# A change to a kernel

A Trainium2 kernel in raw Bass. Each change is traced through the code before it is run; then its result is given, and at the end why.

## The inputs

From the reference program:

~~~python
kernel_name = 'mk_sandwich_d1_jaxref_r8_1535c7'
~~~

The reference program's inputs, by name, type and shape:

~~~text
L0_attn_x: float32 [4, 512, 256]
L0_attn_q_project: float32 [2048, 256]
L0_attn_k_project: float32 [512, 256]
L0_attn_v_project: float32 [512, 256]
L0_attn_q_bias: float32 [2048]
L0_attn_k_bias: float32 [512]
L0_attn_v_bias: float32 [512]
L0_attn_o_project: float32 [256, 2048]
L0_attn_ln_weight: float32 [256]
L0_ffn_ln1_w: float32 [256]
L0_ffn_wq: float32 [256, 2048]
L0_ffn_wk: float32 [256, 512]
L0_ffn_wv: float32 [256, 512]
L0_ffn_wo: float32 [2048, 256]
L0_ffn_ln2_w: float32 [256]
L0_ffn_gate_w: float32 [256, 8]
L0_ffn_w1: float32 [8, 256, 1024]
L0_ffn_w2: float32 [8, 1024, 256]
L0_ffn_w3: float32 [8, 256, 1024]
~~~

## The kernel

This version passes the check below. Parts that the changes do not touch are left out, as marked.

~~~python
from contextlib import ExitStack
import concourse.bass as bass
from concourse import mybir
F32 = mybir.dt.float32
F32R = mybir.dt.float32r
BF16 = mybir.dt.bfloat16
I32 = mybir.dt.int32
U32 = mybir.dt.uint32
ALU = mybir.AluOpType
ACT = mybir.ActivationFunctionType
AX_X = mybir.AxisListType.X
P = 128
B, S, H = 4, 512, 256
T = B * S
TILES = T // P
KT = H // P
QT = S // P
G = 4
QROWS = 512
QTILES = QROWS // P
WROWS = QROWS + 2 * P
PROJ = WROWS // P
T_K, T_V = QTILES, QTILES + 1
STEPS = B * G
D1, D2 = 128, 64
E, F = 8, 1024
FT = F // P
TB = T // 512
LN_EPS = 1e-5
# ... lines 30 to 38 stand in the diff
            wb_in, ob_in, ln_in, gate_in, w1_in, w2_in, w3_in, out):
    with ExitStack() as ctx:
        def sb(name, shape, dt=F32, stack=ctx):
            return stack.enter_context(nc.sbuf_tensor(name, shape, dt))
        def sem(name):
            return ctx.enter_context(nc.semaphore(name))
        bank = [ctx.enter_context(nc.psum_tensor(f"bank{i}", [P, 512], F32)) for i in range(8)]
        score_bank, turn_bank, o_bank, x_bank = bank[0:4], bank[4:6], bank[6], bank[7]
# ... lines 47 to 52 stand in the diff
        causal = sb("causal", [P, P])
        identity_b = sb("identity_b", [P, P], BF16)
        causal_b = sb("causal_b", [P, P], BF16)
        iota_i = sb("iota_i", [P, TILES, E], I32)
        iota_e = sb("iota_e", [P, TILES, E])
        ln_w = sb("ln_w", [P, 3, KT])
        gate_w = sb("gate_w", [P, KT, E])
        stats = sb("stats", [P, TILES, 6])
        mv = sb("mv", [P, TILES, 2])
        square = sb("square", [P, TILES])
        root = sb("root", [P, TILES])
        inv1 = sb("inv1", [P, TILES])
        inv2 = sb("inv2", [P, TILES])
        scale = sb("scale", [P, TILES])
# ... lines 67 to 73 left out
        pick = sb("pick", [P, TILES, E])
        combine = sb("combine", [P, TILES, E])
# ... lines 76 to 95 stand in the diff
        negmax = sb("negmax", [P, N_PROB], stack=both)
# ... lines 97 to 104 stand in the diff
        w3_odd = sb("w3_odd", [P, KT, F])
        w2_odd = sb("w2_odd", [P, FT, H])
        gated = sb("gated", [P, N_GATED, S])
        rectified = sb("rectified", [P, 2, S])
# ... lines 109 to 113 left out
        acc_cleared = sem("acc_cleared")
# ... lines 115 to 127 left out
        down_done = sem("down_done")
        expert_added = sem("expert_added")
# ... lines 130 to 163 stand in the diff
            x_v = x_in.rearrange("(i p) h -> p i h", p=P)
            sp.dma_start(x[:, :, :], x_v).then_inc(x_loaded, 16)
            sp.dma_start(ln_w[:, :, :], ln_in).then_inc(tables_loaded, 16)
            sp.dma_start(bias[:, :, :], ba_in).then_inc(tables_loaded, 16)
            sp.dma_start(cosT[:, :], cos_in).then_inc(tables_loaded, 16)
# ... lines 169 to 176 stand in the diff
            def load_expert(e, par):
                sp.dma_start(w1_sb[par][:, :, :], w1_in[bass.ds(e * H, H), :]
                             .rearrange("(k p) n -> p k n", p=P)).then_inc(weights_loaded[par], 16)
                sp.dma_start(w3_sb[par][:, :, :], w3_in[bass.ds(e * H, H), :]
                             .rearrange("(k p) n -> p k n", p=P)).then_inc(weights_loaded[par], 16)
                sp.dma_start(w2_sb[par][:, :, :], w2_in[bass.ds(e * F, F), :]
                             .rearrange("(k p) n -> p k n", p=P)).then_inc(weights_loaded[par], 16)
            for ph in phases:
# ... lines 185 to 202 stand in the diff
                    sp.wait_ge(down_done, DOWN0 + FT * TB * (2 * pair + par + 1))
                    load_expert(2 * pair + par + 2, par)
            sp.wait_ge(out_ready, 1)
            sp.dma_start(out.rearrange("(i p) h -> p i h", p=P), x[:, :, :]).then_inc(stored, 16)
            sp.wait_ge(stored, 16)
        @block.gpsimd
        def _(pool):
            pool.memset(identity[:, :], 0.0).then_inc(acc_cleared, 1)
            pool.memset(causal[:, :], 0.0).then_inc(acc_cleared, 1)
            pool.wait_ge(acc_cleared, 2)
            pool.affine_select(out=identity[:, :], in_=identity[:, :], compare_op=ALU.not_equal, fill=1.0,
                               base=0, pattern=[[-1, P]], channel_multiplier=1).then_inc(consts_ready, 1)
            pool.affine_select(out=causal[:, :], in_=causal[:, :], compare_op=ALU.is_ge, fill=MASKED,
                               base=0, pattern=[[-1, P]], channel_multiplier=1).then_inc(consts_ready, 1)
            pool.iota(iota_i[:, :, :], pattern=[[0, TILES], [1, E]], base=0, channel_multiplier=0)\
                .then_inc(consts_ready, 1)
            pool.memset(acc[:, :, :], 0.0).then_inc(acc_cleared, 1)
            pool.wait_ge(consts_ready, 3)
# ... lines 221 to 237 stand in the diff
                for b in range(B):
                    pe.wait_ge(rows_ready, B * norm + b + 1)
                    for k in range(KT):
                        for i in range(QT):
                            mm = pe.transpose(bank[KT * b + k][:, i * P:(i + 1) * P],
                                              htok[:, QT * b + i, k * P:(k + 1) * P], identity[:, :])
                        mm.then_inc(rows_turned, 1)
# ... lines 245 to 266 stand in the diff
                    if u % ph.group == 0:
                        pe.wait_ge(c["q_ready"], QTILES * s + u // ph.group + 1)
                    if u == 0:
# ... lines 270 to 280 stand in the diff
                    q = u % QT
                    pe.wait_ge(c["norm_ready"], s * ph.units + u + 1)
                    pe.wait_ge(c["pt_ready"], s * ph.units + u + 1)
                    for k in range(q + 1):
# ... lines 285 to 345 stand in the diff
                turn_rows(ph.number)
                attention(ph)
            turn_rows(2)
            for i in range(TILES):
                for k in range(KT):
                    mm = pe.matmul(logit_bank[:, i * E:(i + 1) * E], hT[:, k, i * P:(i + 1) * P], gate_w[:, k, :],
                                   start=(k == 0), stop=(k == KT - 1))
            mm.then_inc(logits_ready, 1)
            pe.sem_inc(down_done, DOWN0)
            def expert_step(m, tb, par):
                def up(f):
                    pe.wait_ge(gated_ready, FT * m + f + 1)
                    for dst, w in ((up_bank[f % 2], w1_sb[par]), (lin_bank[f % 2], w3_sb[par])):
                        for k in range(KT):
                            mm = pe.matmul(dst[:, :], w[:, k, f * P:(f + 1) * P], hT[:, k, bass.ds(tb * 512, 512)],
                                           start=(k == 0), stop=(k == KT - 1))
                    mm.then_inc(up_ready, 1)
                def down(f):
# ... lines 364 to 366 left out
                    for q in range(QT):
                        mm = pe.matmul(down_bank[q // 2][:, (q % 2) * H:(q % 2 + 1) * H],
# ... lines 369 to 377 left out
            with pe.Fori(0, E // 2) as pair:
                for par in range(2):
                    with pe.Fori(0, TB) as tb:
                        pe.wait_ge(weights_loaded[par], 48 * (pair + 1))
                        expert_step((2 * pair + par) * TB + tb, tb, par)
        @block.scalar
        def _(act):
# ... lines 385 to 389 left out
            def take_rows(norm):
                if norm == 0:
                    act.wait_ge(tables_loaded, 5 * 16)
                for b in range(B):
                    for k in range(KT):
                        act.wait_ge(rows_turned, B * KT * norm + KT * b + k + 1)
                        act.activation(hT[:, k, b * S:(b + 1) * S], bank[KT * b + k][:, :], ACT.Copy,
                                       scale=ln_w[:, norm, k:k + 1]).then_inc(hT_ready, 1)
            def attention(ph):
# ... lines 399 to 442 stand in the diff
                    act.wait_ge(c["max_ready"], s * ph.units + u + 1)
                    act.wait_ge(c["pt_psum_ready"], s * ph.units + u + 1)
                    act.activation(probs[:, i, 0:w], score_bank[u % N_SCORE][:, 0:w], ACT.Exp,
                                   bias=negmax[:, i:i + 1], accum_out=rowsum[:, i:i + 1])\
                        .then_inc(c["probs_ready"], 1)
                def take_turned(s, u):
                    q = u % QT
                    j = u // ph.group
                    i = 0 if ph.first else u // QT % 2
                    act.wait_ge(c["pt_psum_ready"], PTPSUM0 + s * ph.units + u + 1)
                    if u % ph.group == 0:
                        act.wait_ge(c["o_psum_ready"], QTILES * s + j + 1)
# ... lines 455 to 475 stand in the diff
            attention(phases[0])
            for _ in range(3):
                root_of_square()
            take_rows(1)
            attention(phases[1])
# ... lines 481 to 492 left out
        def _(dve):
# ... lines 494 to 514 left out
            def scaled(dst, src, factor, sum_sem=None):
                for i in range(TILES):
                    ins = dve.tensor_scalar(dst[:, i, :], src[:, i, :], factor[:, i:i + 1], shift[:, i:i + 1],
                                            ALU.mult, ALU.add)
                    if sum_sem is not None and i % QT == QT - 1:
                        ins.then_inc(sum_sem, 1)
                if sum_sem is None:
                    link(ins)
            def times(dst, src, factor):
                for i in range(TILES):
                    ins = dve.tensor_scalar(dst[:, i, :], src[:, i, :], factor[:, i:i + 1], None, ALU.mult)
                    if i % QT == QT - 1:
                        ins.then_inc(rows_ready, 1)
            def norm_of_norm(eps):
# ... lines 529 to 531 left out
                link(dve.tensor_tensor(scale[:, :], scale[:, :], var, ALU.mult))
                inverse_root(inv2, scale[:, :], eps)
            def add_norm_of_acc():
# ... lines 535 to 537 left out
                scaled(acc, acc, inv1)
# ... lines 539 to 584 stand in the diff
                    dve.tensor_reduce(negmax[:, i:i + 1], score_bank[u % N_SCORE][:, 0:(u % QT + 1) * P], AX_X,
                                      ALU.max, negate=True).then_inc(c["max_ready"], 1)
                def normalise(s, u):
                    i = u % N_PROB
                    w = (u % QT + 1) * P
                    dve.wait_ge(c["probs_ready"], PROBS0 + s * ph.units + u + 1)
                    dve.reciprocal(rinv[:, i:i + 1], rowsum[:, i:i + 1]).then_inc(c["rinv_ready"], 1)
                    dve.wait_ge(c["rinv_ready"], s * ph.units + u + 1)
                    dve.tensor_scalar(probs[:, i, 0:w], probs[:, i, 0:w], rinv[:, i:i + 1], None, ALU.mult)\
# ... lines 594 to 626 stand in the diff
            minus_mean_times(scale)
            scaled(htok, x, scale, rows_ready)
            dve.wait_ge(acc_cleared, 3)
            attention(phases[0])
# ... lines 631 to 641 left out
            dve.sem_inc(gated_ready, GATED0)
            dve.sem_inc(expert_added, ADDED0)
# ... lines 644 to 712 left out
        "wa_in": np.concatenate([tiles("L0_attn_q_project", QROWS), tiles("L0_attn_k_project", P),
                                 tiles("L0_attn_v_project", P)], axis=2).reshape(G * H, WROWS),
# ... lines 715 to 735 left out
~~~

## The check

Each version is built for the chip and then run in the instruction-level simulator with its race detector on. The run must end, and the outputs must be finite and agree with the reference within bounds. A version can fail by a data race, a semaphore race, a deadlock, NaN or inf, wrong values, a read of memory that it has not written, or a refusal by the build. The simulator fills memory that was never written with NaN and refuses most reads of bytes that still belong to an earlier tile. The race detector takes semaphore waits and drains, with what follows from them, as order. Queue order serves between TensorE's matmuls and transposes, except in the row-tile case below; on another engine it does not order a compute instruction's write after an earlier compute instruction's read, whatever the distance. It also counts as data races, when nothing orders them, two engines on one PSUM bank and 32-partition quadrant, reads included; two matmuls from different row tiles of one tiling mode into one bank and quadrant; and two Pool instructions in which different Q7 cores both read or both write the same 16 partitions, the cores being counted from each operand's start partition. A wait on an engine's compute instruction covers its earlier compute instructions. Most reads of SBUF or PSUM bytes last written under another tensor's name are refused, padding included.

## Change 1, to the kernel above

~~~diff
--- before.py
+++ after.py
@@ -30,9 +30,10 @@
 RMS_A_EPS = 1e-6
 RMS_B_EPS = 1e-5
 MASKED = -1e30
-LAG = 3
+LAG = 4
+VALUES_LAG = 2
 N_SCORE = 4
-N_PROB = 4
+N_PROB = 8
 N_TURN = 2
 N_GATED = 4
 def program(nc, x_in, cos_in, sin_in, wa_in, ba_in, oa_in,
@@ -47,6 +48,10 @@
         up_bank, lin_bank, down_bank, logit_bank = bank[0:2], bank[2:4], bank[4:6], bank[6]
         x = sb("x", [P, TILES, H])
         acc = sb("acc", [P, TILES, H])
+        second_keys = ExitStack()
+        k_hi = sb("k_hi", [P, 2, 2, S], F32R, stack=second_keys)
+        k_lo = sb("k_lo", [P, 2, 2, S], F32R, stack=second_keys)
+        second_keys.close()
         htok = sb("htok", [P, TILES, H])
         hT = sb("hT", [P, KT, T])
         identity = sb("identity", [P, P])
@@ -76,20 +81,20 @@
         both, first_only, second_only = ExitStack(), ExitStack(), ExitStack()
         cosT = sb("cosT", [P, S], stack=first_only)
         sinT = sb("sinT", [P, S], stack=first_only)
-        unroped = sb("unroped", [P, 2, S], stack=first_only)
         times_cos = sb("times_cos", [P, 2, S], stack=first_only)
         times_sin = sb("times_sin", [P, 2, S], stack=first_only)
         qT = sb("qT", [P, QTILES, S], stack=first_only)
+        kT = sb("kT", [P, 2, S], stack=first_only)
         first_only.close()
         w1_even = sb("w1_even", [P, KT, F])
         w3_even = sb("w3_even", [P, KT, F])
         w2_even = sb("w2_even", [P, FT, H])
         bias = sb("bias", [P, G, PROJ], stack=both)
-        w_qkv = sb("w_qkv", [P, KT, WROWS], stack=both)
+        w_qkv = sb("w_qkv", [P, 2, KT, WROWS], stack=both)
         w_o = sb("w_o", [P, QTILES, H], stack=both)
-        kT = sb("kT", [P, S], stack=both)
+        projected = sb("projected", [P, 2, S], stack=both)
         vT = sb("vT", [P, S], stack=both)
-        v = sb("v", [P, QT, P], stack=both)
+        v = sb("v", [P, 2, QT, P], stack=both)
         probs = sb("probs", [P, N_PROB, S], stack=both)
         probsT = sb("probsT", [P, 2, 2, QT, S], stack=both)
         oT = sb("oT", [P, QTILES, S], stack=both)
@@ -97,8 +102,6 @@
         rowsum = sb("rowsum", [P, N_PROB], stack=both)
         rinv = sb("rinv", [P, N_PROB], stack=both)
         q_hl = sb("q_hl", [P, 2 * QTILES, S], F32R, stack=second_only)
-        k_hi = sb("k_hi", [P, 2, S], F32R, stack=second_only)
-        k_lo = sb("k_lo", [P, 2, S], F32R, stack=second_only)
         second_only.close()
         both.close()
         w1_odd = sb("w1_odd", [P, KT, F])
@@ -130,34 +133,94 @@
         stored = sem("stored")
         out_ready = sem("out_ready")
         def attention_sems(tag):
-            names = ["w_loaded", "wo_loaded", "proj_psum_ready", "proj_evacuated", "cos_ready", "sin_ready",
-                     "q_ready", "k_ready", "q_high", "k_high", "v_psum_ready", "v_ready", "scores_ready",
-                     "max_ready", "probs_ready", "rinv_ready", "norm_ready", "pt_psum_ready", "pt_ready",
-                     "o_psum_ready", "oT_ready", "y_psum_ready", "y_added"]
+            names = ["w_loaded", "wo_loaded", "proj_psum_ready", "x_bank_empty", "cos_ready", "sin_ready",
+                     "high_ready", "q_ready", "k_ready", "v_psum_ready", "scores_ready", "max_ready", "probs_ready",
+                     "rinv_ready", "norm_ready", "pt_psum_ready", "pt_ready", "o_psum_ready", "o_bank_empty",
+                     "y_psum_ready"]
             return {n: sem(f"{n}_{tag}") for n in names}
         class Phase:
-            def __init__(self, number, head, w_dram, o_dram):
+            def __init__(self, number, head, w_dram, o_dram, slots):
                 self.number = number
                 self.first = number == 0
                 self.sems = attention_sems("ab"[number])
                 self.units = QROWS // head * QT
                 self.group = self.units // QTILES
                 self.w_dram, self.o_dram = w_dram, o_dram
-        phases = [Phase(0, D1, wa_in, oa_in), Phase(1, D2, wb_in, ob_in)]
+                self.slots = {u: list(ev) for u, ev in slots.items()}
+                for j in range(QTILES):
+                    u = (j + 1) * self.group - 1 + LAG + VALUES_LAG
+                    self.slots.setdefault(u % self.units, []).append(("values", j, -(u // self.units)))
+            def events(self, u, kind):
+                return [e for e in self.slots.get(u, []) if kinds[kind](e)]
+            def before(self, of, event, kind):
+                n = 0
+                for u in range(self.units):
+                    for e in self.slots.get(u, []):
+                        if e == event:
+                            return n
+                        n += kinds[kind](e) and e[2] in of
+                raise ValueError(event)
+            def per_step(self, of, kind):
+                return sum(kinds[kind](e) and e[2] in of for ev in self.slots.values() for e in ev)
+            def number_of(self, s, event, kind):
+                start = PROLOGUE[kind]
+                if isinstance(s, int) and s == 0:
+                    return start + self.before((0, 1), event, kind)
+                if isinstance(s, int) and s == STEPS - 1:
+                    of = (-1, 0)
+                elif isinstance(s, int) and s == STEPS:
+                    of = (-1,)
+                else:
+                    of = (-1, 0, 1)
+                full = self.per_step((-1, 0, 1), kind)
+                start += self.per_step((0, 1), kind)
+                if isinstance(s, int) and s == STEPS:
+                    return (start + full * (STEPS - 2) + self.per_step((-1, 0), kind)
+                            + self.before(of, event, kind))
+                return full * (s - 1) + start + self.before(of, event, kind)
+            def parity_of(self, s, parity, event):
+                return self.number_of(s if isinstance(s, int) else 2 - parity, event, "rotate") % 2
+            def two_before(self, s, event):
+                row = [e for u in sorted(self.slots) for e in self.events(u, "rotate")]
+                n = row.index(event)
+                _, t, d = row[n - 2]
+                d -= n < 2
+                return ("k_ready", s + d + 1) if t == T_K else ("q_ready", QTILES * (s + d) + t + 1)
+        kinds = {
+            "x": lambda e: e[0] in ("project", "output"),
+            "o": lambda e: e[0] in ("values", "turn_v"),
+            "project": lambda e: e[0] == "project",
+            "rotate": lambda e: e[0] == "project" and e[1] != T_V,
+        }
+        FIRST_TILES = (0, 1, 2, T_K, T_V)
+        PROLOGUE = {"x": 5, "o": 1, "project": 5, "rotate": 4}
+        phases = [
+            Phase(0, D1, wa_in, oa_in, {
+                0: [("project", 3, 0)], 2: [("project", T_K, 1)], 4: [("project", 0, 1)], 7: [("output", 0, -1)],
+                8: [("output", 1, -1)], 10: [("project", 1, 1)], 12: [("project", 2, 1)], 14: [("project", T_V, 1)],
+                15: [("turn_v", 0, 1)]}),
+            Phase(1, D2, wb_in, ob_in, {
+                0: [("project", 3, 0)], 2: [("project", T_K, 1)], 7: [("output", 0, -1)], 9: [("output", 1, -1)],
+                11: [("project", 0, 1)], 16: [("project", 1, 1)], 24: [("project", 2, 1)],
+                27: [("project", T_V, 1)], 31: [("turn_v", 0, 1)]}),
+        ]
         PROBS0, PTPSUM0, PT0, OPSUM0 = N_SCORE, N_PROB, N_TURN, 2
         GATED0, DOWN0 = 2, N_GATED
-        Y0, ADDED0 = 1, 1
-        def steps(eng, body):
-            with eng.Fori(0, STEPS - 1) as s:
-                body(s, False)
-            body(STEPS - 1, True)
-        def projection_slot(ph, u):
-            if u >= ph.units:
-                return 3 + u - ph.units
-            return u // ph.group if u % ph.group == ph.group - 1 and u // ph.group < 3 else None
-        def values_slot(ph, u):
-            n = u - LAG
-            return n // ph.group if n >= 0 and n % ph.group == ph.group - 1 else None
+        ADDED0 = 1
+        def steps(eng, slot, ph):
+            def step(s, parity, of, upto=ph.units):
+                for u in range(upto):
+                    slot(s, parity, u, of)
+            step(0, 0, (0, 1))
+            with eng.Fori(0, (STEPS - 2) // 2) as pair:
+                step(2 * pair + 1, 1, (-1, 0, 1))
+                step(2 * pair + 2, 0, (-1, 0, 1))
+            step(STEPS - 1, 1, (-1, 0))
+            step(STEPS, 0, (-1,), max(u for u, ev in ph.slots.items() if any(e[2] == -1 for e in ev)) + 1)
+        def unit_at(ph, s, u, back, of):
+            if u >= back:
+                return (s, u - back) if 0 in of else None
+            return (s - 1, ph.units + u - back) if -1 in of else None
         block = ctx.enter_context(nc.Block())
         @block.sync
         def _(sp):
@@ -169,8 +232,9 @@
             sp.dma_start(sinT[:, :], sin_in).then_inc(tables_loaded, 16)
             sp.dma_start(gate_w[:, :, :], gate_in.rearrange("(k p) e -> p k e", p=P)).then_inc(tables_loaded, 16)
             def load_w(ph, s):
-                sp.dma_start(w_qkv[:, :, :], ph.w_dram[bass.ds((s % G) * H, H), :]
-                             .rearrange("(k p) n -> p k n", p=P)).then_inc(ph.sems["w_loaded"], 16)
+                sp.dma_start(w_qkv[:, bass.ds(s % 2, 1), :, :].rearrange("p a k n -> p (a k) n"),
+                             ph.w_dram[bass.ds((s % G) * H, H), :].rearrange("(k p) n -> p k n", p=P))\
+                    .then_inc(ph.sems["w_loaded"], 16)
             def load_wo(ph, s):
                 sp.dma_start(w_o[:, :, :], ph.o_dram[bass.ds((s % G) * QROWS, QROWS), :]
                              .rearrange("(k p) n -> p k n", p=P)).then_inc(ph.sems["wo_loaded"], 16)
@@ -185,18 +249,21 @@
                 c = ph.sems
                 load_w(ph, 0)
                 load_wo(ph, 0)
+                load_w(ph, 1)
                 if not ph.first:
                     load_expert(0, 0)
-                sp.wait_ge(c["proj_psum_ready"], PROJ)
-                load_w(ph, 1)
-                with sp.Fori(0, STEPS - 2) as s:
-                    sp.wait_ge(c["proj_psum_ready"], PROJ * (s + 2))
+                last_tile = ("project", 3, 0)
+                sp.wait_ge(c["proj_psum_ready"], ph.number_of(0, last_tile, "project") + 1)
+                load_w(ph, 2)
+                with sp.Fori(1, STEPS - 2) as s:
+                    sp.wait_ge(c["proj_psum_ready"], ph.number_of(s, last_tile, "project") + 1)
                     load_w(ph, s + 2)
-                    sp.wait_ge(c["y_psum_ready"], 2 * (s + 1))
-                    load_wo(ph, s + 1)
-                sp.wait_ge(c["y_psum_ready"], 2 * (STEPS - 1))
-                load_wo(ph, STEPS - 1)
-                sp.wait_ge(c["y_added"], Y0 + 2 * STEPS)
+                    sp.wait_ge(c["y_psum_ready"], 2 * s)
+                    load_wo(ph, s)
+                for s in (STEPS - 2, STEPS - 1):
+                    sp.wait_ge(c["y_psum_ready"], 2 * s)
+                    load_wo(ph, s)
+                sp.wait_ge(c["x_bank_empty"], ph.number_of(STEPS, ("output", 1, -1), "x") + 1)
             load_expert(1, 1)
             with sp.Fori(0, E // 2 - 1) as pair:
                 for par in range(2):
@@ -221,17 +288,53 @@
             pool.tensor_copy(identity_b[:, :], identity[:, :]).then_inc(small_ready, 1)
             pool.tensor_copy(causal_b[:, :], causal[:, :]).then_inc(small_ready, 1)
             pool.tensor_copy(iota_e[:, :, :], iota_i[:, :, :]).then_inc(small_ready, 1)
-            c = phases[0].sems
             pool.wait_ge(tables_loaded, 5 * 16)
-            def times_cosine(sp_, t):
-                pool.wait_ge(c["proj_evacuated"], PROJ * sp_ + t + 1)
-                pool.tensor_tensor(times_cos[:, t % 2, :], unroped[:, t % 2, :], cosT[:, :], ALU.mult)\
-                    .then_inc(c["cos_ready"], 1)
-            for t in range(T_K + 1):
-                times_cosine(0, t)
-            with pool.Fori(1, STEPS) as s:
-                for t in range(T_K + 1):
-                    times_cosine(s, t)
+            def attention(ph):
+                c = ph.sems
+                def take_projected(sp_, t, parity, i, x_number, number):
+                    pool.wait_ge(c["x_bank_empty"], x_number + 1)
+                    if ph.first:
+                        pool.tensor_tensor(times_cos[:, i, :], projected[:, i, :], cosT[:, :], ALU.mult)\
+                            .then_inc(c["cos_ready"], 1)
+                        return
+                    high_seen = number + 1
+                    if t < T_K:
+                        if not (isinstance(sp_, int) and sp_ == 0):
+                            pool.wait_ge(c["scores_ready"], (sp_ - 1) * ph.units + (t + 1) * ph.group)
+                        halves = (slice(0, D2), slice(D2, P))
+                        for n in range(2):
+                            ins = pool.tensor_copy(q_hl[halves[n], 2 * t + n, :], projected[halves[n], i, :])
+                        ins.then_inc(c["high_ready"], 1)
+                        pool.wait_ge(c["high_ready"], high_seen)
+                        for n in range(2):
+                            ins = pool.tensor_tensor(q_hl[halves[1 - n], 2 * t + n, :], projected[halves[n], i, :],
+                                                     q_hl[halves[n], 2 * t + n, :].bitcast(F32), ALU.subtract)
+                        ins.then_inc(c["q_ready"], 1)
+                        return
+                    buf = parity
+                    for kv in range(2):
+                        rows = slice(kv * D2, (kv + 1) * D2)
+                        for half in range(2):
+                            ins = pool.tensor_copy(k_hi[half * D2:(half + 1) * D2, buf, kv, :], projected[rows, i, :])
+                    ins.then_inc(c["high_ready"], 1)
+                    pool.wait_ge(c["high_ready"], high_seen)
+                    for kv in range(2):
+                        rows = slice(kv * D2, (kv + 1) * D2)
+                        for half in range(2):
+                            ins = pool.tensor_tensor(k_lo[half * D2:(half + 1) * D2, buf, kv, :],
+                                                     projected[rows, i, :], k_hi[rows, buf, kv, :].bitcast(F32),
+                                                     ALU.subtract)
+                    ins.then_inc(c["k_ready"], 1)
+                for n, t in enumerate(FIRST_TILES[:-1]):
+                    take_projected(0, t, 0, n % 2, n, n)
+                def slot(s, parity, u, of):
+                    for e in ph.events(u, "rotate"):
+                        if e[2] in of:
+                            take_projected(s + e[2], e[1], (parity + e[2]) % 2, ph.parity_of(s, parity, e),
+                                           ph.number_of(s, e, "x"), ph.number_of(s, e, "rotate"))
+                steps(pool, slot, ph)
+            attention(phases[0])
+            attention(phases[1])
         @block.tensor
         def _(pe):
             def turn_rows(norm):
@@ -245,22 +348,24 @@
                 pe.wait_ge(hT_ready, B * KT * (norm + 1))
             def attention(ph):
                 c = ph.sems
-                def project(sp_, t):
-                    if t == 0:
+                def project(sp_, t, parity, x_number):
+                    if x_number is not None:
+                        pe.wait_ge(c["x_bank_empty"], x_number)
+                    if t == T_K or (isinstance(sp_, int) and sp_ == 0):
                         pe.wait_ge(c["w_loaded"], 16 * (sp_ + 1))
-                    else:
-                        pe.wait_ge(c["proj_evacuated"], PROJ * sp_ + t)
                     b = sp_ // G
                     for k in range(KT):
-                        mm = pe.matmul(x_bank[:, :], w_qkv[:, k, t * P:(t + 1) * P],
+                        mm = pe.matmul(x_bank[:, :], w_qkv[:, parity, k, t * P:(t + 1) * P],
                                        hT[:, k, bass.ds(b * S, S)], start=(k == 0), stop=(k == KT - 1))
                     mm.then_inc(c["proj_psum_ready"], 1)
-                def turn_v(sp_):
-                    pe.wait_ge(c["proj_evacuated"], PROJ * (sp_ + 1))
+                def turn_v(x_number, o_number):
+                    pe.wait_ge(c["x_bank_empty"], x_number + 1)
+                    if o_number is not None:
+                        pe.wait_ge(c["o_bank_empty"], o_number)
                     for i in range(QT):
                         mm = pe.transpose(o_bank[:, i * P:(i + 1) * P], vT[:, i * P:(i + 1) * P], identity[:, :])
                     mm.then_inc(c["v_psum_ready"], 1)
-                def scores(s, u):
+                def scores(s, parity, u):
                     h, q = u // QT, u % QT
                     w = (q + 1) * P
                     dst = score_bank[u % N_SCORE]
@@ -270,11 +375,12 @@
                         pe.wait_ge(c["k_ready"], s + 1)
                     pe.wait_ge(c["probs_ready"], s * ph.units + u + 1)
                     if ph.first:
-                        pe.matmul(dst[:, 0:w], qT[:, h, q * P:w], kT[:, 0:w], start=True, stop=False)
+                        pe.matmul(dst[:, 0:w], qT[:, h, q * P:w], kT[:, parity, 0:w], start=True, stop=False)
                     else:
-                        kv = h // 4
-                        pe.matmul(dst[:, 0:w], q_hl[:, h, q * P:w], k_hi[:, kv, 0:w], start=True, stop=False)
-                        pe.matmul(dst[:, 0:w], q_hl[:, h, q * P:w], k_lo[:, kv, 0:w], start=False, stop=False)
+                        kv, wide = h // 4, max(w, 2 * P)
+                        for n, part in enumerate((k_hi, k_lo)):
+                            pe.matmul(dst[:, 0:wide], q_hl[:, h, q * P:w], part[:, parity, kv, 0:wide],
+                                      start=(n == 0), stop=False)
                     pe.matmul(dst[:, q * P:w], identity_b[:, :], causal_b[:, :], start=False, stop=True)\
                         .then_inc(c["scores_ready"], 1)
                 def turn(s, u):
@@ -285,61 +391,55 @@
                         mm = pe.transpose(turn_bank[u % N_TURN][:, k * P:(k + 1) * P],
                                           probs[:, u % N_PROB, k * P:(k + 1) * P], identity[:, :])
                     mm.then_inc(c["pt_psum_ready"], 1)
-                def values(s, j):
-                    if j == 0:
-                        pe.wait_ge(c["v_ready"], s + 1)
-                        pe.wait_ge(c["y_added"], Y0 + 2 * s)
-                    else:
-                        pe.wait_ge(c["oT_ready"], QTILES * s + j)
+                def values(s, parity, j, o_number):
+                    pe.wait_ge(c["o_bank_empty"], o_number)
                     pe.wait_ge(c["pt_ready"], PT0 + s * ph.units + (j + 1) * ph.group)
                     for k in range(QT):
                         if ph.first:
-                            mm = pe.matmul(o_bank[:, k * P:S], v[:, k, :], probsT[:, j % 2, 0, k, k * P:S],
+                            mm = pe.matmul(o_bank[:, k * P:S], v[:, parity, k, :], probsT[:, j % 2, 0, k, k * P:S],
                                            start=(k == 0), stop=(k == QT - 1))
                         else:
                             kv = j // 2
                             for i in range(2):
                                 mm = pe.matmul(o_bank[i * D2:(i + 1) * D2, k * P:S],
-                                               v[:, k, kv * D2:(kv + 1) * D2], probsT[:, j % 2, i, k, k * P:S],
-                                               start=(k == 0), stop=(k == QT - 1))
+                                               v[:, parity, k, kv * D2:(kv + 1) * D2],
+                                               probsT[:, j % 2, i, k, k * P:S], start=(k == 0), stop=(k == QT - 1))
                     mm.then_inc(c["o_psum_ready"], 1)
-                def output(s, i, dst):
+                def output(s, i, x_number, o_number):
+                    if i == 0:
+                        pe.wait_ge(c["wo_loaded"], 16 * (s + 1))
+                        pe.wait_ge(c["o_bank_empty"], o_number + 1)
+                    pe.wait_ge(c["x_bank_empty"], x_number)
                     for q in range(2 * i, 2 * i + 2):
                         for j in range(QTILES):
-                            mm = pe.matmul(dst[:, (q % 2) * H:(q % 2 + 1) * H], oT[:, j, q * P:(q + 1) * P],
+                            mm = pe.matmul(x_bank[:, (q % 2) * H:(q % 2 + 1) * H], oT[:, j, q * P:(q + 1) * P],
                                            w_o[:, j, :], start=(j == 0), stop=(j == QTILES - 1))
                     mm.then_inc(c["y_psum_ready"], 1)
                 pe.sem_inc(c["pt_psum_ready"], PTPSUM0)
                 pe.sem_inc(c["o_psum_ready"], OPSUM0)
-                for t in range(PROJ):
-                    project(0, t)
-                turn_v(0)
-                def body(s, last):
-                    for u in range(ph.units + LAG):
-                        if u < ph.units:
-                            scores(s, u)
-                        if u >= LAG:
-                            turn(s, u - LAG)
-                        t = projection_slot(ph, u)
-                        if t is not None and not last:
-                            if t == 0:
-                                pe.wait_ge(c["y_added"], Y0 + 2 * s)
-                            project(s + 1, t)
-                        j = values_slot(ph, u)
-                        if j is not None:
-                            values(s, j)
-                    pe.wait_ge(c["wo_loaded"], 16 * (s + 1))
-                    pe.wait_ge(c["oT_ready"], QTILES * (s + 1))
-                    if last:
-                        pe.wait_ge(c["y_added"], Y0 + 2 * s)
-                    else:
-                        pe.wait_ge(c["proj_evacuated"], PROJ * (s + 2))
-                    output(s, 0, x_bank)
-                    if not last:
-                        turn_v(s + 1)
-                        pe.wait_ge(c["v_ready"], s + 2)
-                    output(s, 1, o_bank)
-                steps(pe, body)
+                for n, t in enumerate(FIRST_TILES):
+                    project(0, t, 0, n if n else None)
+                turn_v(len(FIRST_TILES) - 1, None)
+                def slot(s, parity, u, of):
+                    if 0 in of and u < ph.units:
+                        scores(s, parity, u)
+                    back = unit_at(ph, s, u, LAG, of)
+                    if back:
+                        turn(*back)
+                    for e in ph.slots.get(u, []):
+                        kind, arg, d = e
+                        if d not in of:
+                            continue
+                        if kind == "project":
+                            project(s + d, arg, (parity + d) % 2, ph.number_of(s, e, "x"))
+                        elif kind == "turn_v":
+                            turn_v(ph.number_of(s, ("project", T_V, 1), "x"), ph.number_of(s, e, "o"))
+                        elif kind == "values":
+                            values(s + d, (parity + d) % 2, arg, ph.number_of(s, e, "o"))
+                        else:
+                            output(s + d, arg, ph.number_of(s, e, "x"),
+                                   ph.number_of(s, ("values", QTILES - 1, -1), "o"))
+                steps(pe, slot, ph)
             pe.wait_ge(consts_ready, 2)
             pe.wait_ge(small_ready, 2)
             for ph in phases:
@@ -399,44 +499,26 @@
                 c = ph.sems
                 act.sem_inc(c["probs_ready"], PROBS0)
                 act.sem_inc(c["pt_ready"], PT0)
-                def take_projection(sp_, t, is_first):
-                    act.wait_ge(c["proj_psum_ready"], PROJ * sp_ + t + 1)
+                def take_projection(sp_, t, i, number, before):
+                    act.wait_ge(c["proj_psum_ready"], number + 1)
                     if t == T_V:
-                        if not is_first:
-                            act.wait_ge(c["v_psum_ready"], sp_)
-                        if ph.first:
-                            act.activation(vT[:, :], x_bank[:, :], ACT.Identity,
-                                           bias=bias[:, bass.ds(sp_ % G, 1), t])\
-                                .then_inc(c["proj_evacuated"], 1)
-                        else:
-                            act.activation(vT[:, :], x_bank[:, :], ACT.Copy).then_inc(c["proj_evacuated"], 1)
-                        return
+                        dst = vT[:, :]
+                        before = ("v_psum_ready", sp_)
+                    else:
+                        dst = projected[:, i, :]
+                    if before[0] and not (isinstance(before[1], int) and before[1] == 0):
+                        act.wait_ge(c[before[0]], before[1])
                     if ph.first:
-                        if t >= 2:
-                            act.wait_ge(c["q_ready"], QTILES * sp_ + t - 1)
-                        elif not is_first:
-                            act.wait_ge(c["k_ready" if t == 0 else "q_ready"], (1 if t == 0 else QTILES) * sp_)
-                        act.activation(unroped[:, t % 2, :], x_bank[:, :], ACT.Identity,
-                                       bias=bias[:, bass.ds(sp_ % G, 1), t]).then_inc(c["proj_evacuated"], 1)
-                        return
-                    if t < T_K:
-                        if not is_first:
-                            act.wait_ge(c["scores_ready"], (sp_ - 1) * ph.units + (t + 1) * ph.group)
-                        act.activation(q_hl[0:D2, 2 * t, :], x_bank[0:D2, :], ACT.Copy, scale=D2 ** -0.5)
-                        act.activation(q_hl[D2:P, 2 * t + 1, :], x_bank[D2:P, :], ACT.Copy, scale=D2 ** -0.5)\
-                            .then_inc(c["q_high"], 1)
+                        ins = act.activation(dst, x_bank[:, :], ACT.Identity, bias=bias[:, bass.ds(sp_ % G, 1), t])
+                    elif t < T_K:
+                        ins = act.activation(dst, x_bank[:, :], ACT.Copy, scale=D2 ** -0.5)
                     else:
-                        if not is_first:
-                            act.wait_ge(c["scores_ready"], sp_ * ph.units)
-                        for kv in range(2):
-                            for half in range(2):
-                                ins = act.activation(k_hi[half * D2:(half + 1) * D2, kv, :],
-                                                     x_bank[kv * D2:(kv + 1) * D2, :], ACT.Copy)
-                        ins.then_inc(c["k_high"], 1)
-                def take_v(sp_):
+                        ins = act.activation(dst, x_bank[:, :], ACT.Copy)
+                    ins.then_inc(c["x_bank_empty"], 1)
+                def take_v(sp_, parity):
                     act.wait_ge(c["v_psum_ready"], sp_ + 1)
-                    act.activation(v[:, :, :], o_bank[:, :].rearrange("p (i d) -> p i d", i=QT), ACT.Copy)\
-                        .then_inc(c["v_ready"], 1)
+                    act.activation(v[:, parity, :, :], o_bank[:, :].rearrange("p (i d) -> p i d", i=QT), ACT.Copy)\
+                        .then_inc(c["o_bank_empty"], 1)
                 def exponentials(s, u):
                     w = (u % QT + 1) * P
                     i = u % N_PROB
@@ -455,21 +537,27 @@
                     act.activation(probsT[:, j % 2, i, 0:q + 1, q * P:(q + 1) * P],
                                    turn_bank[u % N_TURN][:, 0:(q + 1) * P].rearrange("p (k n) -> p k n", n=P),
                                    ACT.Copy).then_inc(c["pt_ready"], 1)
-                for t in range(PROJ):
-                    take_projection(0, t, True)
-                take_v(0)
-                def body(s, last):
-                    for u in range(ph.units + LAG):
-                        if u < ph.units:
-                            exponentials(s, u)
-                        if u >= LAG:
-                            take_turned(s, u - LAG)
-                        t = projection_slot(ph, u)
-                        if t is not None and not last:
-                            take_projection(s + 1, t, False)
-                    if not last:
-                        take_v(s + 1)
-                steps(act, body)
+                for n, t in enumerate(FIRST_TILES):
+                    take_projection(0, t, n % 2, n, ("q_ready", max(n - 1, 0)))
+                take_v(0, 0)
+                def slot(s, parity, u, of):
+                    if 0 in of and u < ph.units:
+                        exponentials(s, u)
+                    back = unit_at(ph, s, u, LAG, of)
+                    if back:
+                        take_turned(*back)
+                    for e in ph.slots.get(u, []):
+                        kind, arg, d = e
+                        if d not in of:
+                            continue
+                        if kind == "project" and arg == T_V:
+                            take_projection(s + d, arg, None, ph.number_of(s, e, "project"), None)
+                        elif kind == "project":
+                            take_projection(s + d, arg, ph.parity_of(s, parity, e), ph.number_of(s, e, "project"),
+                                            ph.two_before(s, e))
+                        elif kind == "turn_v":
+                            take_v(s + d, (parity + d) % 2)
+                steps(act, slot, ph)
             root_of_square()
             root_of_square()
             take_rows(0)
@@ -539,46 +627,20 @@
                 return dve.tensor_tensor(x[:, :, :], x[:, :, :], acc[:, :, :], ALU.add)
             def attention(ph):
                 c = ph.sems
-                def take_projection(sp_, t, is_first):
-                    if t == T_V:
-                        return
+                def rotate(sp_, t, parity, i, x_number, number):
                     queries = t < T_K
-                    def wait_unused():
-                        if not is_first:
-                            dve.wait_ge(c["scores_ready"], (sp_ - 1) * ph.units + (t + 1) * ph.group if queries
-                                        else sp_ * ph.units)
-                    if ph.first:
-                        i = t % 2
-                        dve.wait_ge(c["proj_evacuated"], PROJ * sp_ + t + 1)
-                        dve.tensor_tensor(times_sin[0:D1 // 2, i, :], unroped[D1 // 2:D1, i, :],
-                                          sinT[D1 // 2:D1, :], ALU.mult)
-                        dve.tensor_tensor(times_sin[D1 // 2:D1, i, :], unroped[0:D1 // 2, i, :],
-                                          sinT[0:D1 // 2, :], ALU.mult).then_inc(c["sin_ready"], 1)
-                        dve.wait_ge(c["sin_ready"], (T_K + 1) * sp_ + t + 1)
-                        dve.wait_ge(c["cos_ready"], (T_K + 1) * sp_ + t + 1)
-                        wait_unused()
-                        dst = qT[:, t, :] if queries else kT[:, :]
-                        dve.tensor_tensor(dst, times_cos[:, i, :], times_sin[:, i, :], ALU.add)\
-                            .then_inc(c["q_ready" if queries else "k_ready"], 1)
-                        return
-                    if queries:
-                        dve.wait_ge(c["q_high"], QTILES * sp_ + t + 1)
-                        dve.scalar_tensor_tensor(out=q_hl[D2:P, 2 * t, :], in0=x_bank[0:D2, :], scalar=D2 ** -0.5,
-                                                 in1=q_hl[0:D2, 2 * t, :].bitcast(F32),
-                                                 op0=ALU.mult, op1=ALU.subtract)
-                        dve.scalar_tensor_tensor(out=q_hl[0:D2, 2 * t + 1, :], in0=x_bank[D2:P, :],
-                                                 scalar=D2 ** -0.5, in1=q_hl[D2:P, 2 * t + 1, :].bitcast(F32),
-                                                 op0=ALU.mult, op1=ALU.subtract).then_inc(c["q_ready"], 1)
-                    else:
-                        dve.wait_ge(c["k_high"], sp_ + 1)
-                        for kv in range(2):
-                            part = slice(kv * D2, (kv + 1) * D2)
-                            for half in range(2):
-                                ins = dve.tensor_tensor(k_lo[half * D2:(half + 1) * D2, kv, :], x_bank[part, :],
-                                                        k_hi[part, kv, :].bitcast(F32), ALU.subtract)
-                        ins.then_inc(c["k_ready"], 1)
-                    dve.wait_ge(c["q_ready" if queries else "k_ready"], QTILES * sp_ + t + 1 if queries else sp_ + 1)
-                    dve.sem_inc(c["proj_evacuated"], 1)
+                    dve.wait_ge(c["x_bank_empty"], x_number + 1)
+                    dve.tensor_tensor(times_sin[0:D1 // 2, i, :], projected[D1 // 2:D1, i, :],
+                                      sinT[D1 // 2:D1, :], ALU.mult)
+                    dve.tensor_tensor(times_sin[D1 // 2:D1, i, :], projected[0:D1 // 2, i, :],
+                                      sinT[0:D1 // 2, :], ALU.mult).then_inc(c["sin_ready"], 1)
+                    dve.wait_ge(c["sin_ready"], number + 1)
+                    dve.wait_ge(c["cos_ready"], number + 1)
+                    if queries and not (isinstance(sp_, int) and sp_ == 0):
+                        dve.wait_ge(c["scores_ready"], (sp_ - 1) * ph.units + (t + 1) * ph.group)
+                    dst = qT[:, t, :] if queries else kT[:, parity, :]
+                    dve.tensor_tensor(dst, times_cos[:, i, :], times_sin[:, i, :], ALU.add)\
+                        .then_inc(c["q_ready" if queries else "k_ready"], 1)
                 def maximum(s, u):
                     i = u % N_PROB
                     dve.wait_ge(c["scores_ready"], s * ph.units + u + 1)
@@ -594,33 +656,40 @@
                         .then_inc(c["norm_ready"], 1)
                 def take_values(s, j):
                     dve.wait_ge(c["o_psum_ready"], OPSUM0 + QTILES * s + j + 1)
-                    dve.tensor_copy(oT[:, j, :], o_bank[:, :]).then_inc(c["oT_ready"], 1)
-                def add_output(s, i, src):
+                    if j == 0 and not (isinstance(s, int) and s == 0):
+                        dve.wait_ge(c["y_psum_ready"], 2 * s)
+                    dve.tensor_copy(oT[:, j, :], o_bank[:, :]).then_inc(c["o_bank_empty"], 1)
+                def add_output(s, i, x_number):
                     dve.wait_ge(c["y_psum_ready"], 2 * s + i + 1)
-                    dve.wait_ge(c["y_added"], Y0 + 2 * s)
+                    dve.wait_ge(c["x_bank_empty"], x_number)
                     b = s // G
                     dst = acc[:, bass.ds(b * QT + 2 * i, 2), :]
-                    dve.tensor_tensor(dst, dst, src[:, :].rearrange("p (i h) -> p i h", i=2), ALU.add)\
-                        .then_inc(c["y_added"], 1)
-                dve.sem_inc(c["y_added"], Y0)
-                for t in range(PROJ):
-                    take_projection(0, t, True)
-                def body(s, last):
-                    for u in range(ph.units + LAG):
-                        if u < ph.units:
-                            maximum(s, u)
-                        if 1 <= u <= ph.units:
-                            normalise(s, u - 1)
-                        t = projection_slot(ph, u)
-                        if t is not None and not last:
-                            take_projection(s + 1, t, False)
-                        j = values_slot(ph, u)
-                        if j is not None:
-                            take_values(s, j)
-                    add_output(s, 0, x_bank)
-                    add_output(s, 1, o_bank)
-                steps(dve, body)
-                dve.wait_ge(c["y_added"], Y0 + 2 * STEPS)
+                    dve.tensor_tensor(dst, dst, x_bank[:, :].rearrange("p (i h) -> p i h", i=2), ALU.add)\
+                        .then_inc(c["x_bank_empty"], 1)
+                if ph.first:
+                    for n, t in enumerate(FIRST_TILES[:-1]):
+                        rotate(0, t, 0, n % 2, n, n)
+                def slot(s, parity, u, of):
+                    if 0 in of and u < ph.units:
+                        maximum(s, u)
+                    back = unit_at(ph, s, u, 1, of)
+                    if back:
+                        normalise(*back)
+                    if ph.first and u >= 1:
+                        for e in ph.events(u - 1, "rotate"):
+                            if e[2] in of:
+                                rotate(s + e[2], e[1], (parity + e[2]) % 2, ph.parity_of(s, parity, e),
+                                       ph.number_of(s, e, "x"), ph.number_of(s, e, "rotate"))
+                    for e in ph.slots.get(u, []):
+                        kind, arg, d = e
+                        if d not in of:
+                            continue
+                        if kind == "values":
+                            take_values(s + d, arg)
+                        elif kind == "output":
+                            add_output(s + d, arg, ph.number_of(s, e, "x"))
+                steps(dve, slot, ph)
+                dve.wait_ge(c["x_bank_empty"], ph.number_of(STEPS, ("output", 1, -1), "x") + 1)
             dve.wait_ge(x_loaded, 16)
             norm_of_norm(RMS_A_EPS)
             link(dve.tensor_tensor(scale[:, :], inv1[:, :], inv2[:, :], ALU.mult))
~~~

### Trace

1. The diff in order.
 - Constants: LAG 3 to 4, VALUES_LAG 2, N_PROB 4 to 8.
 - k_hi and k_lo, now [P,2,2,S], lie in a stack closed before `htok`. unroped goes, projected arrives, kT [P,2,S] joins first_only, w_qkv and v are doubled.
 - Semaphores: x_bank_empty, o_bank_empty and high_ready replace proj_evacuated, v_ready, oT_ready, y_added, q_high and k_high.
 - Phase gains slot tables and number_of; steps runs step 0, 7 pairs, step 15 and a tail.
 - SP: load_w goes to slot s%2 and is issued earlier; load_wo stays single.
 - Pool: a times_cos or high/low split per projection, in both phases.
 - PE: projections, values, turn_v and outputs sit in slots; phase 1 scores are at least 256 wide.
 - ACT: evacuates x_bank to projected or vT. DVE: rotate, take_values, add_output.

2. Space. first_only is 2048+2048+4096+4096+8192+4096 = 24576 B, and the even weights are 3 x 8192 = 24576 B, so both overlays end together. both grows by 6144 (w_qkv) + 2048 (projected against kT) + 2048 (v) + 8192 (probs), and second_only drops 8192: about 10 KiB net. The printed buffers come to some 193 KiB against about 208 KiB usable, more than 5 KiB away.

3. Does k_hi/k_lo collide with `htok`? Each takes 2·2·512·4 = 8192 B, together htok's 16384 B. Pool's first k_hi write follows x_bank_empty, which follows ACT's wait on proj_psum_ready, which follows the turn_rows(1) transposes in PE order. DVE rewrites htok for norm 2 only after its final x_bank_empty wait, behind all scores. k_hi is written in full before scores read it (`k_ready`). Ordered.

4. Can x_bank_empty be met by different increments, since ACT and DVE both add to it? Prologue numbers are 0 to 4. Phase 0, step 0: project 3 waits 5, T_K waits 6, and so on. Each PE write waits for the previous count, and each consumer waits for that PE write (`proj_psum_ready` or `y_psum_ready`), so the increments form a chain. o_bank_empty is chained alike: turn_v 0, then values wait 1. At step 1 the project count is 5+6 = 11; SP's wait is 12 for tile 3, which matches.

5. Buffer reuse of projected. Rotate order is 0,1,2,K, then 3,K,0,1,2. For step 0 tile 3 (rotate 4, slot 0), `two_before` picks row[-2], tile 1, giving q_ready 2, whereas the real earlier user is tile 2. Is that a race? ACT has already run `exponentials(0,0)`, whose max_ready wait follows scores(0,0), which waits k_ready 1. That instruction comes after tile 2's rotation on the same engine, and a wait covers earlier instructions. T_K at slot 2 reuses the prologue K's slot, covered by the same wait. Tile 0 then waits q_ready 4, which is tile 3. Closed by the k_ready wait. Five rotations per step make parity alternate, as `2 - parity` reproduces.

6. Probability buffers. exp(u) waits for turn(u-8) through PTPSUM0 = 8. negmax(u) follows scores(u), which waits exp(u-4). rinv(u) follows exp(u), hence turn(u-8), hence norm_ready(u-8). kT and k_hi of parity s+1 are rewritten after project T_K at step s, behind all scores of s-1. v's new parity is written after values of s-1, which end in slot 5 of step s for phase 0. oT's first write waits `y_psum_ready` 2*s. Nothing open.

7. Pool operands. All are SBUF, and inputs share a start partition: `projected[halves[n]]` with `q_hl[halves[n]]`, and `projected[rows]` with `k_hi[rows, buf, kv]`. The 64-row forms all use cores 0 to 3 counted from their start, so 64-79 is always core 0 in phase 1. The 128-row phase 0 multiplies are separated by phase 1's x_bank_empty wait. The subtraction waits high_ready. Wide scores read fully written k and write columns nobody reads; the mask matmul covers only q*P:w.

8. Removed waits around the weights. Before, SP ran load_w(0), waited `proj_psum_ready` >= PROJ, then load_w(1). PE could only reach that count after w_loaded 16, so one w_qkv DMA was in flight at a time. Now the printed lines are `load_w(ph, 0)`, `load_wo(ph, 0)`, `load_w(ph, 1)`, with no wait between. Both w loads add 16 to the same w_loaded.

9. What does PE wait for? At project(0,0): `pe.wait_ge(c["w_loaded"], 16 * (sp_ + 1))`, that is 16. Is load 0 forced to finish first? Nothing waits for load 0 before load 1 is issued. The Trainium skill on DMA engines states that completion is not FIFO per issuing engine, and that with two DMAs in flight on one semaphore a wait for the first can pass on the second's early increments. So 16 may be, for instance, 10 from load 0 and 6 from load 1. Different buffers (slots 0 and 1) do not help the count.

10. Does it recur? At step 0 SP waits proj count 6 (tile 3, slot 0), then issues load_w(2). PE waits w_loaded 32 only at T_K in slot 2. Load 1 has no waiter before load 2 is issued, so 32 can be met from loads 1 and 2. Middle trip s: load_w(s+2) follows slot 0 of step s, while load s+1 is first awaited in slot 2. The pattern stands on all trips until the last load.

11. Contrast with other DMA semaphores. wo_loaded: load_wo(s) follows y_psum_ready 2*s, so output(s-1) has already waited for load s-1; one in flight. weights_loaded is one per parity, and each wait of 48 takes a whole set, the next set following down_done. tables_loaded is awaited in full at 80. Only w_loaded has partial waits with a second load in flight.

12. Deadlock trips. Phase 0 values sit at slots 9, 13, then 1 and 5 of the next step, before outputs at 7 and 8; o_bank's turn_v is at 15. take_turned for group j+2 starts at slot 4j+12, after values j at 4j+9. load_wo(s) comes during step s, and its reader is in step s+1. No cycle appears.

13. Weighing. The arithmetic of numbers, the overlay and the Pool split hold in the lines printed. The one fault found is the shared w_loaded with two DMAs outstanding, present at the very first projection wait on every schedule. A semaphore race should be reported there, ahead of any stale read. The remaining doubt is whether the detector would treat same-queue DMA increments as ordered, which the Trainium skill does not support.

Verdict before the run: it fails with a semaphore race (chance of passing: 19 in 100).

### Result

The version failed with a semaphore race.

~~~text
SemaphoreRace: PE (I-600) waits for semaphore $123 w_loaded_a >= 16, which can be met by SP (I-58) (incremented it to 16) and also by SP (I-60) (incremented it to 32): on hardware the wait may pass after either.
~~~

## Trying a fix

Steps 8 to 10 found it: PE's `w_loaded_a` wait for 16 counts load 0 (SP I-58, to 16), yet load 1 (SP I-60, to 32) is in flight too. Each load must await its predecessor; `load_w` covers both phases and every trip.

~~~diff
--- before.py
+++ after.py
@@ -233,4 +233,6 @@
             sp.dma_start(gate_w[:, :, :], gate_in.rearrange("(k p) e -> p k e", p=P)).then_inc(tables_loaded, 16)
             def load_w(ph, s):
+                if not (isinstance(s, int) and s == 0):
+                    sp.wait_ge(ph.sems["w_loaded"], 16 * s)
                 sp.dma_start(w_qkv[:, bass.ds(s % 2, 1), :, :].rearrange("p a k n -> p (a k) n"),
                              ph.w_dram[bass.ds((s % G) * H, H), :].rearrange("(k p) n -> p k n", p=P))\
~~~

Load s now starts only after 16 * s, so its increments follow all those that PE's earlier wait counts, even if PE waits later. Both slots and the early issue stay. SP waits only on a DMA already issued, so no cycle forms, and neither space nor any count changes. The remaining risk is a second fault hidden behind this first report, in the slot schedule, the overlays or the Pool split; the recount found none. Chance of passing: 80 in 100.

The patched version passed the check.

The run confirms that ordering each load behind its predecessor ends the report with the double buffers kept; the patched version was not run on a chip. It cures the fault with more order than needed. "Each load must await its predecessor" is too strong: a semaphore per slot would do. "The early issue" stays only in part: load 1 now awaits load 0, and the added wait also holds `load_wo(ph, s)` and, in phase 1, `load_expert(0, 0)`.

## Why change 1 failed

The deciding rule is on the Trainium skill's DMA page: one semaphore per in-flight slot, where a wait counts fewer than all the loads in flight on it. Two loads may share one where the next load's increments are ordered after the earlier wait, or after the increments that this wait counts. In the old kernel `sp.wait_ge(c["proj_psum_ready"], PROJ)` gave that order, since PE reached the count only after its own wait for the weights. The page reports stale reads on trn2 from such sharing, so a chip could read stale weights too (not run).

The trace in hindsight. The verdict before the run was right. Step 9 decided it, with step 8 showing which wait had gone and step 10 the recurrence; 6, 12 and 32 recount correctly.

Step 2 says "some 193 KiB": the printed buffers add up to 195,160 B unpadded, about 190.6 KiB, and left-out lines may add more. Its conclusion holds.

Step 3's order for norm 2 rests partly on left-out DVE lines. Step 11's "Only w_loaded has partial waits with a second load in flight" holds against `wo_loaded`, `weights_loaded` and `tables_loaded`.

The message settles step 13's doubt about increments on the same queue. The patched version differs from the failing one only by the wait in `load_w`, so its run shows that the space, the reuse of `projected` and the slot order meet the check with that wait in place.

To carry over. When a DMA prefetch into a second buffer is issued earlier, check whether a wait for the first load's count can be met while the next load on that semaphore is in flight; give each in-flight slot its own semaphore, or issue the next load only after the first has landed, which gives up their overlap.
